# A change to a kernel

A Trainium2 kernel in Tile for eight cores. Each change is traced through the code before it is run; then its result is given, and at the end why.

## The inputs

From the reference program:

~~~python
kernel_name = 'mk_seq_postln_d1_jaxref_r8_caba97'
~~~

The reference program's inputs, by name, type and shape, before any split over the cores:

~~~text
L0_attn_x: bfloat16 [8, 256, 128]
L0_attn_gamma: bfloat16 [128]
L0_attn_beta: bfloat16 [128]
L0_attn_w_qkv: bfloat16 [384, 128]
L0_ffn_wq: bfloat16 [128, 128]
L0_ffn_wk: bfloat16 [32, 128]
L0_ffn_wv: bfloat16 [32, 128]
L0_ffn_wo: bfloat16 [128, 128]
L0_ffn_q_gain: bfloat16 [16]
L0_ffn_k_gain: bfloat16 [4]
L0_ffn_fc_s1: bfloat16 [8, 128, 64]
L0_ffn_fc_s2: bfloat16 [8, 512, 64]
L0_ffn_fc_mix: bfloat16 [8, 512, 128]
L0_ffn_fc_logits: bfloat16 [8]
L0_ffn_pj_s1: bfloat16 [8, 512, 64]
L0_ffn_pj_s2: bfloat16 [8, 128, 64]
L0_ffn_pj_mix: bfloat16 [8, 128, 512]
L0_ffn_pj_logits: bfloat16 [8]
~~~

## The kernel

This version passes the check below.

~~~python
import math
import ml_dtypes
import numpy as np
import concourse.bass as bass
from concourse import mybir
from concourse.libnrt import PhysicalAddress, get_dma_mask_from_physical
BF = mybir.dt.bfloat16
F32 = mybir.dt.float32
U32 = mybir.dt.uint32
ALU = mybir.AluOpType
ACT = mybir.ActivationFunctionType
AX = mybir.AxisListType
ET = mybir.EngineType
LN_EPS = 1e-5
EPS = 1e-6
ISQ8 = 8.0 ** -0.5
def input_shard_spec():
    return {"L0_attn_x": (("core_a", "core_b", "hbm"), None, None)}
def _consts():
    p = np.arange(128)
    maskj = (((p[:, None] // 8) % 4) == np.arange(4)[None, :]).astype(np.float64)
    t = np.arange(256, dtype=np.float32)
    inv = 1.0 / 10000.0 ** (np.arange(0, 8, 2, dtype=np.float32) / 8)
    fr = np.outer(t, inv).astype(np.float32)
    cos, sin = np.cos(fr), np.sin(fr)
    cs = np.concatenate([cos, cos, sin, sin], axis=1)
    cs = cs.reshape(2, 128, 16).transpose(1, 0, 2).reshape(128, 32)
    cf = np.concatenate([cs, maskj], axis=1).astype(np.float32)
    return np.ascontiguousarray(cf)
def _bc(ap, pos, n):
    u = ap.unsqueeze(pos)
    shape = list(u.shape)
    shape[pos] = n
    return u.broadcast_to(shape)
def kernel(tc, ins, outs):
    nc = tc.nc
    out = outs[0]
    x = ins["L0_attn_x"]
    V, S, G, T, SP = nc.vector, nc.scalar, nc.gpsimd, nc.tensor, nc.sync
    cf_d = nc.inline_tensor(_consts(), name="cf_const")
    with (
        tc.sbuf_pool(name="sb", bufs=1) as sb,
        tc.psum_pool(name="pm", bufs=1) as pm,
    ):
        uid = [0]
        def st(shape, dt=BF, name=None):
            uid[0] += 1
            return sb.tile(shape, dt, name=f"{name or 't'}_{uid[0]}")
        BUFS = {"sc": 4, "mid": 2, "w": 1, "po": 1}
        def pt_(tag, shape, dt=F32):
            uid[0] += 1
            return pm.tile(shape, dt, name=f"{tag}_{uid[0]}", tag=tag, bufs=BUFS[tag])
        cf = st([128, 36], F32, "cf")
        xall = st([128, 2, 128], BF, "x")
        xt = [xall[:, t] for t in range(2)]
        wqkv = st([128, 3, 128], BF, "wqkv")
        w2n = st([128, 128], BF, "w2n")
        w2kv = st([64, 128], BF, "w2kv")
        won = st([128, 128], BF, "won")
        gb = st([128, 2], BF, "gb")
        gains = st([128, 20], BF, "gains")
        lg = st([128, 2, 8], BF, "lg")
        ident = st([128, 128], BF, "ident")[:]
        causal = st([128, 128], BF, "causal")[:]
        maskf = cf[:, 32:36]
        ln_eps = st([128, 1], F32, "eps")
        vaug = [st([128, 16, 9], BF, f"va{t}") for t in range(2)]
        vaug2 = [st([128, 4, 9], BF, f"vb{t}") for t in range(2)]
        qp = [st([128, 20, 32], BF, f"qp{t}") for t in range(2)]
        names = ("fc", "pj")
        nin = {"fc": 2, "pj": 8}
        nt_in = {"fc": 1, "pj": 4}
        nt_out = {"fc": 4, "pj": 1}
        S1 = {n: st([128, nt_in[n], 128], BF, f"s1{n}") for n in names}
        S2 = {n: [st([128, nt_out[n], 128], BF, f"s2{n}") for _ in range(2)] for n in names}
        WM = {n: [st([128, nt_out[n], nin[n] * 64], BF, f"wm{n}") for _ in range(2)] for n in names}
        D = [st([128, 24, 64], BF, f"D{k}") for k in range(2)]
        mine = st([128, 2, 128], BF, "mine")
        every = st([128, 8, 2, 128], BF, "every")
        with tc.manual_schedule(engines={ET.PE, ET.Activation, ET.DVE, ET.Pool, ET.SP}):
            SP.dma_start(xall[:], x[0].rearrange("(t p) e -> p t e", p=128))
            SP.dma_start(wqkv[:], ins["L0_attn_w_qkv"].rearrange("(c p) e -> p c e", p=128))
            for i, n in enumerate(("L0_ffn_fc_logits", "L0_ffn_pj_logits")):
                SP.dma_start(lg[:, i, :], _bc(ins[n][:], 0, 128))
            SP.dma_start(cf[:], cf_d[:, :])
            S.dma_start(gb[:, 0:1], ins["L0_attn_gamma"][:].unsqueeze(1))
            S.dma_start(gb[:, 1:2], ins["L0_attn_beta"][:].unsqueeze(1))
            S.preload_act_table_set("natural_log_exp_and_others")
            G.memset(ident, 0.0)
            G.affine_select(out=ident, in_=ident, pattern=[[-1, 128]], compare_op=ALU.not_equal,
                            fill=1.0, base=0, channel_multiplier=1)
            G.dma_start(w2n[:], ins["L0_ffn_wq"][:, :])
            G.dma_start(w2kv[0:32, :], ins["L0_ffn_wk"][:, :])
            G.dma_start(w2kv[32:64, :], ins["L0_ffn_wv"][:, :])
            G.memset(causal, 1.0)
            G.affine_select(out=causal, in_=causal, pattern=[[1, 128]], compare_op=ALU.is_ge,
                            fill=0.0, base=0, channel_multiplier=-1)
            G.dma_start(gains[:, 0:16], _bc(ins["L0_ffn_q_gain"][:], 0, 128))
            G.dma_start(gains[:, 16:20], _bc(ins["L0_ffn_k_gain"][:], 0, 128))
            G.dma_start(won[:], ins["L0_ffn_wo"][:, :])
            V.memset(ln_eps[:], LN_EPS)
            for v in vaug + vaug2:
                V.memset(v[:], 1.0)
            for v in qp:
                V.memset(v[:], 0.0)
            for n in names:
                for k in range(2):
                    V.memset(S2[n][k][:], 0.0)
            mv1 = st([128, 2, 2], F32, "mv")
            bs1 = [st([128, 6], F32, "bs") for _ in range(2)]
            for t in range(2):
                V.bn_stats(bs1[t][:], xt[t])
            for t in range(2):
                V.bn_aggr(mv1[:, t], bs1[t][:])
            ln1 = st([128, 2], F32, "ln1")
            rs1 = st([128, 2], F32, "rs1")
            S.activation(ln1[:], mv1[:, :, 1], ACT.Ln, bias=ln_eps[:])
            S.activation(rs1[:], ln1[:], ACT.Exp, scale=-0.5)
            wT = st([128, 3, 128], BF, "wT")
            pw3 = pt_("w", [128, 3, 128], BF)
            for c in range(3):
                T.transpose(pw3[:, c, :], wqkv[:, c, :], ident)
            S.copy(wT[:], pw3[:])
            xn = [st([128, 128], BF, f"xn{t}") for t in range(2)]
            xnT = [st([128, 128], BF, f"xnT{t}") for t in range(2)]
            psx = [pt_("sc", [128, 128], BF) for _ in range(2)]
            for t in range(2):
                V.tensor_scalar(xn[t][:], xt[t], mv1[:, t, 0:1], rs1[:, t : t + 1], ALU.subtract, ALU.mult)
                T.transpose(psx[t][:], xn[t][:], ident)
            top = st([128, 2, 8], F32, "top")
            idx = st([128, 2, 8], U32, "idx")
            lgf = st([128, 2, 8], F32, "lgf")
            V.tensor_copy(lgf[:], lg[:])
            for t in range(2):
                V.tensor_scalar(xnT[t][:], psx[t][:], gb[:, 0:1], gb[:, 1:2], ALU.mult, ALU.add)
            for i in (1, 0):
                V.max(top[:, i, :], lgf[:, i, :])
            for i in (1, 0):
                V.max_index(idx[:, i, :], top[:, i, :], lgf[:, i, :])
            e2 = st([128, 2, 2], F32, "e2")
            V.tensor_tensor(e2[:], top[:, :, 0:2], _bc(top[:, :, 0], 2, 2), ALU.subtract)
            def vload(E, i, k):
                return E.value_load(idx[0:1, i, k : k + 1], min_val=0, max_val=7)
            def load_bank(i, k, r, parts):
                n = names[i]
                if "w" in parts:
                    SP.dma_start(
                        WM[n][k][:],
                        ins[f"L0_ffn_{n}_mix"][bass.ds(r, 1)].rearrange("b (t p) e -> p (b t) e", p=128),
                    )
                if "1" in parts:
                    SP.dma_start(
                        S1[n][:, :, bass.ts(k, 64)],
                        ins[f"L0_ffn_{n}_s1"][bass.ds(r, 1)].rearrange("b (t p) e -> p (b t) e", p=128),
                    )
                if "2" in parts:
                    s2v = ins[f"L0_ffn_{n}_s2"][bass.ds(r, 1)].rearrange("b (t a p) e -> a p (b t) e", a=2, p=64)
                    for a in range(2):
                        SP.dma_start(S2[n][k][64 * a : 64 * a + 64, :, bass.ts(a, 64)], s2v[a])
            rp = [vload(SP, 1, k) for k in range(2)]
            for k in range(2):
                load_bank(1, k, rp[k], "w")
            rf = [vload(SP, 0, k) for k in range(2)]
            for k in range(2):
                load_bank(0, k, rf[k], "w2")
            for k in range(2):
                load_bank(0, k, rf[k], "1")
            for k in range(2):
                load_bank(1, k, rp[k], "12")
            qbd = [st([128, 4, 128], BF, f"qbd{t}") for t in range(2)]
            kT = [st([128, 128], BF, f"kT{t}") for t in range(2)]
            pqa = [pt_("mid", [128, 2, 128]) for _ in range(2)]
            pqb = [pt_(("w", "po")[t], [128, 128]) for t in range(2)]
            pv_ = pt_("sc", [128, 2, 128])
            for t in range(2):
                T.matmul(pqa[t][:, 0, :], lhsT=wT[:, 0, :], rhs=xnT[t][:], start=True, stop=True)
                T.matmul(pqa[t][:, 1, :], lhsT=wT[:, 1, :], rhs=xnT[t][:], start=True, stop=True)
                T.matmul(pqb[t][:], lhsT=wT[:, 0, :], rhs=xnT[t][:], start=True, stop=True)
            for t in range(2):
                T.matmul(pv_[:, t, :], lhsT=xnT[t][:], rhs=wT[:, 2, :], start=True, stop=True)
            def qk_evac(t):
                V.tensor_tensor(qbd[t][:, 0:2], _bc(pqa[t][:, 0, :], 1, 2), _bc(maskf[:, 0:2], 2, 128), ALU.mult)
                for j in (2, 3):
                    S.activation(qbd[t][:, j, :], pqb[t][:], ACT.Copy, scale=maskf[:, j : j + 1])
                V.tensor_copy(kT[t][:], pqa[t][:, 1, :])
            def v_evac():
                for t in range(2):
                    V.tensor_copy(vaug[t][:, :, 0:8], pv_[:, t, :].rearrange("p (h d) -> p h d", d=8))
            qk2 = [st([128, 5, 128], BF, f"qk2{t}") for t in range(2)]
            q2 = [v[:, 0:4] for v in qk2]
            k2 = [v[:, 4] for v in qk2]
            x2T = [st([128, 128], BF, f"x2T{t}") for t in range(2)]
            po_all = pt_("po", [128, 2, 16, 9])
            half = [(0, 0, g) for g in range(4)] + [(1, 1, g) for g in range(4)] + [(1, 0, g) for g in range(4)]
            UN = [(a, t, kt, g) for a in range(2) for (t, kt, g) in half]
            sct, pt = {}, {}
            def score(n):
                a, t, kt, g = UN[n]
                K, q, k = ((32, qbd, kT), (8, q2, k2))[a]
                sct[n] = pt_("sc", [128, 4, 128])
                T.matmul(
                    sct[n][:], lhsT=k[kt][32 * g : 32 * g + K, :], rhs=q[t][32 * g : 32 * g + K, :, :],
                    start=True, stop=True, tile_position=(32 * g, 0),
                )
            def ex(n):
                pt[n] = st([128, 4, 128], BF, "p")
                S.activation(pt[n][:], sct[n][:], ACT.Exp, scale=ISQ8)
            def mask(n, E=V):
                if E is V:
                    V.tensor_tensor(pt[n][:], pt[n][:], _bc(causal, 1, 4), ALU.mult)
                else:
                    G.affine_select(
                        out=pt[n][:], in_=pt[n][:], pattern=[[0, 4], [1, 128]],
                        compare_op=ALU.is_ge, fill=0.0, base=0, channel_multiplier=-1,
                    )
            def pv(n):
                a, t, kt, g = UN[n]
                for j in range(4):
                    h = 4 * g + j
                    v = vaug2[kt][:, g, :] if a else vaug[kt][:, h, :]
                    ns = [n] if t == 0 else [n - 4, n]
                    for i, m in enumerate(ns):
                        mk = UN[m][2]
                        v = vaug2[mk][:, g, :] if a else vaug[mk][:, h, :]
                        T.matmul(
                            po_all[:, t, h, :], lhsT=pt[m][:, j, :], rhs=v,
                            start=(i == 0), stop=(i == len(ns) - 1),
                        )
            def norm(t):
                rc = st([128, 16], F32, "rc")
                V.reciprocal(rc[:], po_all[:, t, :, 8])
                o = st([128, 16, 8], BF, "o")
                V.tensor_tensor(o[:], po_all[:, t, :, 0:8], _bc(rc[:], 2, 8), ALU.mult)
                return o[:].rearrange("p h d -> p (h d)")
            wc = st([128, 352], BF, "wc")
            cx = {}
            cmean = st([128, 2], F32, "cm")
            def prep_wc_s():
                junk = st([128, 128], BF, "junk")
                for i, (w, n) in enumerate(((w2n, 128), (w2kv, 64))):
                    S.activation(junk[:n], w[:], ACT.Copy, scale=1.0 / 128, accum_out=cmean[:n, i : i + 1])
            def prep_wc_a():
                for i, (k, w, n) in enumerate((("q", w2n, 128), ("kv", w2kv, 64))):
                    cx[k] = st([128, 128], BF, "cw")
                    V.tensor_scalar(cx[k][:n], w[:], cmean[:n, i : i + 1], None, ALU.subtract)
            def prep_wc_b():
                pq = pt_("w", [128, 192], BF)
                T.transpose(pq[:, 0:128], cx["q"][:], ident)
                T.transpose(pq[:, 128:192], cx["kv"][:64], ident[:64, :64])
                cx["p"] = pq
            def prep_wc_c():
                pq = cx["p"]
                V.tensor_copy(
                    wc[:, 0:128].rearrange("p (j g d) -> p j g d", j=4, g=4),
                    pq[:, 0:128].rearrange("p (g j d) -> p j g d", j=4, g=4),
                )
                V.tensor_copy(wc[:, 128:160], pq[:, 128:160])
                V.tensor_copy(wc[:, 320:352], pq[:, 160:192])
            def prep_wc_r():
                wv_ = wc[:, 0:160].rearrange("p (s h d) -> p s h d", h=2, d=4)
                wr_ = wc[:, 160:320].rearrange("p (s h d) -> p s h d", h=2, d=4)
                G.tensor_copy(wr_[:, :, 0, :], wv_[:, :, 1, :])
                G.tensor_scalar(wr_[:, :, 1, :], wv_[:, :, 0, :], -1.0, None, ALU.mult)
            tab = [st([128, 2, 20, 8], F32, "tab") for _ in range(2)]
            gsg = st([128, 20], F32, "gsg")
            def prep_tab(t):
                if t == 0:
                    G.tensor_copy(
                        gsg[:, 0:16].rearrange("p (j g) -> p j g", j=4),
                        gains[:, 0:16].rearrange("p (g j) -> p j g", j=4),
                    )
                    G.tensor_copy(gsg[:, 16:20], gains[:, 16:20])
                for i in range(2):
                    G.tensor_tensor(
                        tab[t][:, i], _bc(gsg[:], 2, 8),
                        _bc(cf[:, t * 16 + i * 8 : t * 16 + i * 8 + 8], 1, 20), ALU.mult,
                    )
            cc_ = st([128, 3], F32, "cc")
            def coef_b():
                sm = st([128, 2], F32, "sm")
                ii = st([128, 2], U32, "ii")
                V.tensor_reduce(sm[:], e2[:], AX.X, ALU.add)
                V.tensor_scalar(ii[:], idx[:, 0, 0:2], 1, None, ALU.bitwise_and)
                V.reciprocal(sm[:], sm[:])
                odd = st([128, 2], F32, "odd")
                ccol = st([128, 2], F32, "ccol")
                for k in range(2):
                    pk = slice(64 * k, 64 * k + 64)
                    V.tensor_tensor(ccol[pk, :], e2[pk, :, k], sm[pk, :], ALU.mult)
                    V.tensor_copy(odd[pk, 1:2], ii[pk, k : k + 1])
                V.tensor_tensor(cc_[:, 1:2], odd[:, 1:2], ccol[:, 0:1], ALU.mult)
                V.tensor_tensor(cc_[:, 0:1], ccol[:, 0:1], cc_[:, 1:2], ALU.subtract)
                V.tensor_copy(cc_[:, 2:3], ccol[:, 1:2])
            def evac(E, dst, src):
                (V.tensor_copy if E is V else S.copy)(dst, src)
            woT = st([128, 128], BF, "woT")
            A = [st([128, 128], BF, f"A{d}") for d in range(2)]
            T2f = st([128, 2, 512], BF, "T2f")
            Wfc = st([128, 512], BF, "Wfc")
            WoFc = st([128, 512], BF, "WoFc")
            s1T = st([128, 512], BF, "s1T")
            T2p = st([128, 8, 128], BF, "T2p")
            Wpj = st([128, 4, 128], BF, "Wpj")
            wp = {}
            def roll(k, h):
                if h == 0:
                    wp["r", k] = vload(G, 1, k)
                src = WM["pj"][k][:, 0].rearrange("p (d g) -> p g d", g=8)
                G.tensor_copy(D[k][:, bass.ds((16, 8)[h] - wp["r", k], 8), :], src)
            def wo_pe():
                wp["wo"] = pt_("w", [128, 128], BF)
                T.transpose(wp["wo"][:], won[:], ident)
            def a_pe():
                wp["a"] = pt_("w", [128, 128], BF)
                T.transpose(wp["a"][:], S1["fc"][:, 0, :], ident)
            def a_ev(E):
                for d in range(2):
                    V.tensor_scalar(A[d][:], wp["a"][:], cc_[:, d : d + 1], None, ALU.mult)
            def t2f_pe(g, ts=range(4)):
                if ts[0] == 0:
                    wp["t", g] = pt_("w", [128, 512])
                p2 = wp["t", g]
                for t in ts:
                    for k in range(2):
                        T.matmul(
                            p2[64 * k : 64 * k + 64, bass.ts(t, 128)],
                            lhsT=WM["fc"][k][:, t, :].rearrange("p (d g) -> p g d", g=2)[:, g, :],
                            rhs=S2["fc"][k][:, t, :], start=True, stop=True, tile_position=(0, 64 * k),
                        )
            def wfc_pe():
                wp["f"] = pt_("w", [128, 512])
                for d in range(2):
                    for g in range(2):
                        T.matmul(
                            wp["f"][64 * g : 64 * g + 64, :], lhsT=A[d][:, bass.ts(g, 64)],
                            rhs=T2f[:, (g + d) % 2, :], start=(d == 0), stop=(d == 1), tile_position=(0, 64 * g),
                        )
            def wofc_pe():
                wp["of"] = pt_("w", [128, 512])
                T.matmul(wp["of"][:], lhsT=won[:], rhs=Wfc[:], start=True, stop=True)
            def s1p_pe():
                wp["s1"] = pt_("w", [128, 512], BF)
                for t in range(4):
                    T.transpose(wp["s1"][:, bass.ts(t, 128)], S1["pj"][:, t, :], ident)
            def s1p_ev():
                V.tensor_scalar(s1T[:], wp["s1"][:], cc_[:, 2:3], None, ALU.mult)
            def t2p_pe(h):
                p2 = wp["p", h] = pt_("w", [128, 4, 128])
                for g in range(4):
                    for k in range(2):
                        T.matmul(
                            p2[64 * k : 64 * k + 64, g, :], lhsT=D[k][:, 8 + 4 * h + g, :],
                            rhs=S2["pj"][k][:, 0, :], start=True, stop=True, tile_position=(0, 64 * k),
                        )
            def wpj_pe():
                pw = wp["pj"] = pt_("w", [128, 4, 128])
                for g in range(8):
                    T.matmul(
                        pw[64 * (g % 2) : 64 * (g % 2) + 64, g // 2, :],
                        lhsT=s1T[:, bass.ts(g, 64)], rhs=T2p[:, g, :], start=True, stop=True,
                        tile_position=(0, 64 * (g % 2)),
                    )
            c = [dict(), dict()]
            def ch_T0(t):
                c[t]["ps"] = pt_("mid", [128, 128])
                T.matmul(c[t]["ps"][:], lhsT=xt[t], rhs=ident, start=True, stop=False)
            def ch_T1(t):
                T.matmul(c[t]["ps"][:], lhsT=c[t]["o"], rhs=ident, start=False, stop=True)
            def ch_y(t, E):
                yT = c[t]["yT"] = st([128, 128], BF, "yT")
                y = c[t]["y"] = st([128, 128], BF, "y")
                if E is V:
                    evac(V, yT[:], c[t]["ps"][:])
                V.tensor_tensor(y[:], c[t]["o"], xt[t], ALU.add)
                if E is not V:
                    evac(E, yT[:], c[t]["ps"][:])
                bs = st([128, 6], F32, "bs")
                mv = c[t]["mv"] = st([128, 2], F32, "mv")
                V.bn_stats(bs[:], y[:])
                V.bn_aggr(mv[:], bs[:])
            def ch_pp(t):
                c[t]["pa"] = pt_("mid", [128, 160])
                T.matmul(c[t]["pa"][:], lhsT=c[t]["yT"][:], rhs=wc[:, 0:160], start=True, stop=True)
                c[t]["pp"] = pt_("mid", [128, 352])
                T.matmul(c[t]["pp"][:], lhsT=c[t]["yT"][:], rhs=wc[:], start=True, stop=True)
            def ch_u(t):
                ms = c[t]["ms"] = st([128, 22], F32, "ms")
                u1 = c[t]["u1"] = st([128, 1], F32, "u1")
                v = c[t]["mv"][:, 1:2]
                V.tensor_scalar(u1[:], v, EPS * (1 + EPS), EPS * EPS * LN_EPS, ALU.mult, ALU.add)
                V.tensor_scalar(ms[:, 20:21], v, 1 - EPS * EPS, EPS * LN_EPS * (1 - EPS), ALU.mult, ALU.add)
                V.tensor_scalar(ms[:, 21:22], v, 1 - EPS * (1 + EPS), LN_EPS * (1 - EPS * EPS), ALU.mult, ALU.add)
            def p3(ap):
                return ap.rearrange("p (s d) -> p s d", d=8)
            def ch_sq(t):
                c[t]["sq"] = st([128, 20, 8], F32, "sq")
                S.activation(c[t]["sq"][:], p3(c[t]["pa"][:]), ACT.Square, scale=ISQ8)
            def ch_t1(t):
                c[t]["t1"] = st([128, 20, 8], F32, "t1")
                V.tensor_tensor(c[t]["t1"][:], p3(c[t]["pp"][:, 0:160]), tab[t][:, 0], ALU.mult)
            def ch_red(t):
                V.tensor_reduce(c[t]["ms"][:, 0:20], c[t]["sq"][:], AX.X, ALU.add)
            def ch_ln(t):
                rr = c[t]["rr"] = st([128, 22], F32, "rr")
                S.activation(rr[:], c[t]["ms"][:], ACT.Ln, bias=c[t]["u1"][:])
            def ch_exp(t):
                rr = c[t]["rr"]
                S.activation(rr[:], rr[:], ACT.Exp, scale=-0.5)
            def ch_t2(t):
                t2 = st([128, 20, 8], F32, "t2")
                V.tensor_tensor(t2[:], p3(c[t]["pp"][:, 160:320]), tab[t][:, 1], ALU.mult)
                V.tensor_tensor(c[t]["t1"][:], c[t]["t1"][:], t2[:], ALU.add)
            def ch_qp(t):
                V.tensor_tensor(qp[t][:, :, 0:8], c[t]["t1"][:], _bc(c[t]["rr"][:, 0:20], 2, 8), ALU.mult)
            def ch_vb(t):
                V.tensor_scalar(vaug2[t][:, :, 0:8], p3(c[t]["pp"][:, 320:352]),
                                c[t]["rr"][:, 20:21], None, ALU.mult)
            def ch_tr(t):
                p = c[t]["pt"] = pt_("mid", [128, 5, 128], BF)
                for s in (4, 0, 1, 2, 3):
                    T.transpose(p[:, s, :], qp[t][:, 4 * s : 4 * s + 4, :].rearrange("p a b -> p (a b)"), ident)
            def ch_ev(t):
                p = c[t]["pt"]
                V.tensor_copy(qk2[t][:], p[:])
            def x2_a(t):
                xx = c[t]["xx"] = st([128, 128], BF, "x2")
                V.tensor_scalar(xx[:], c[t]["y"][:], c[t]["mv"][:, 0:1], c[t]["rr"][:, 21:22],
                                ALU.subtract, ALU.mult)
            def x2_b(t):
                c[t]["px"] = pt_("w", [128, 128], BF)
                T.transpose(c[t]["px"][:], c[t]["xx"][:], ident)
            def x2_c(t):
                V.tensor_copy(x2T[t][:], c[t]["px"][:])
            f = [dict(), dict()]
            def f_T(t):
                f[t]["ps"] = pt_("w", [128, 128], BF)
                T.transpose(f[t]["ps"][:], f[t]["o"], ident)
                f[t]["yT"] = st([128, 128], BF, "y2T")
                V.tensor_copy(f[t]["yT"][:], f[t]["ps"][:])
            def f_h(t):
                yT = f[t]["yT"]
                if t:
                    pa, pb = pt_("sc", [128, 2, 128]), pt_("sc", [128, 2, 128])
                    f[t]["ph"] = (pa[:], pb[:])
                    dst = [pa[:, 0], pa[:, 1], pb[:, 0], pb[:, 1]]
                    f[t]["px"] = pt_("sc", [128, 128])
                    f[t]["pj"] = pt_("mid", [128, 128])
                else:
                    pa = pt_("mid", [128, 4, 128])
                    f[t]["ph"] = (pa[:],)
                    dst = [pa[:, i] for i in range(4)]
                    f[t]["px"] = pt_("mid", [128, 128])
                px = f[t]["px"]
                for i in range(4):
                    cs = bass.ts(i, 128)
                    T.matmul(dst[i], lhsT=Wfc[:, cs], rhs=x2T[t][:], start=True, stop=False)
                    T.matmul(dst[i], lhsT=WoFc[:, cs], rhs=yT[:], start=False, stop=True)
                T.matmul(px[:], lhsT=x2T[t][:], rhs=ident, start=True, stop=False)
                T.matmul(px[:], lhsT=yT[:], rhs=woT[:], start=False, stop=True)
            def f_r(t):
                ph, px = f[t]["ph"], f[t]["px"]
                hs = f[t]["hs"] = st([128, 4, 128], BF, "hs")
                hr = st([128, 4, 128], BF, "hr")
                n = 2 if t else 4
                V.tensor_scalar(hr[:, 0:n], ph[0], 0.0, None, ALU.max)
                V.tensor_tensor(hs[:, 0:n], hr[:, 0:n], hr[:, 0:n], ALU.mult)
                if t:
                    S.activation(hr[:, 2:4], ph[1], ACT.Relu)
                    S.activation(hs[:, 2:4], hr[:, 2:4], ACT.Square)
                ss = f[t]["ss"] = st([128, 1], F32, "ss")
                sqj = st([128, 128], F32, "sqj")
                x3 = f[t]["x3"] = st([128, 128], F32, "x3")
                S.activation(sqj[:], px[:], ACT.Square, accum_out=ss[:])
                S.copy(x3[:], px[:])
                V.tensor_scalar(ss[:], ss[:], 1.0 / 128, EPS, ALU.mult, ALU.add)
                V.reciprocal(ss[:], ss[:])
            def f_p(t):
                if t == 0:
                    f[t]["pj"] = pt_("mid", [128, 128])
                pj, hs = f[t]["pj"], f[t]["hs"]
                for i in range(4):
                    T.matmul(pj[:], lhsT=hs[:, i, :], rhs=Wpj[:, i, :], start=(i == 0), stop=(i == 3))
                x4 = f[t]["x4"] = st([128, 128], F32, "x4")
                V.scalar_tensor_tensor(x4[:], pj[:], f[t]["ss"][:], f[t]["x3"][:], ALU.mult, ALU.add)
                bs = st([128, 6], F32, "bs")
                mv = f[t]["mv"] = st([128, 2], F32, "mv")
                V.bn_stats(bs[:], x4[:])
                V.bn_aggr(mv[:], bs[:])
            def f_n(t):
                rs = st([128, 2], F32, "rs")
                mv = f[t]["mv"]
                S.activation(rs[:, 0:1], mv[:, 1:2], ACT.Ln, bias=ln_eps[:])
                S.activation(rs[:, 1:2], rs[:, 0:1], ACT.Exp, scale=-0.5)
                V.tensor_scalar(mine[:, t, :], f[t]["x4"][:], mv[:, 0:1], rs[:, 1:2], ALU.subtract, ALU.mult)
            prep_wc_s()
            S.activation(e2[:], e2[:], ACT.Exp)
            prep_wc_a()
            qk_evac(0)
            qk_evac(1)
            v_evac()
            prep_wc_b()
            prep_wc_c()
            for n in range(4):
                score(n)
            prep_tab(0)
            prep_wc_r()
            ch_T0(0)
            wo_pe()
            coef_b()
            ex(0); ex(1)
            mask(0); mask(1)
            score(4); score(5); pv(0); pv(1)
            ex(2); mask(2); ex(3); mask(3)
            evac(V, woT[:], wp["wo"][:])
            score(6); score(7); pv(2); pv(3)
            ex(4); mask(4, G); ex(5); mask(5, G)
            c[0]["o"] = norm(0)
            score(8); score(9); ch_T1(0)
            ex(6); mask(6, G); ex(7); mask(7, G)
            prep_tab(1); roll(0, 0); roll(0, 1); roll(1, 0); roll(1, 1)
            ch_y(0, V)
            score(10); score(11)
            ch_pp(0)
            ex(8); ch_u(0)
            ex(9); ch_sq(0); ch_t1(0); ch_red(0)
            pv(8); pv(9)
            ex(10); ch_ln(0); ch_t2(0); a_pe(); a_ev(V); pv(10)
            t2f_pe(0)
            ex(11); ch_exp(0); evac(S, T2f[:, 0], wp["t", 0][:])
            ch_qp(0); ch_vb(0)
            pv(11); ch_T0(1)
            c[1]["o"] = norm(1)
            ch_tr(0)
            ch_T1(1)
            t2f_pe(1, (0, 1))
            ch_ev(0)
            ch_y(1, S)
            ch_pp(1)
            for n in range(12, 16):
                score(n)
            t2f_pe(1, (2, 3))
            ch_u(1)
            ch_sq(1); ch_t1(1); ch_red(1)
            ex(12); ch_ln(1); ch_t2(1); mask(12)
            ex(13); ch_exp(1); mask(13); ch_qp(1);
            evac(S, T2f[:, 1], wp["t", 1][:])
            ch_vb(1); ex(14); mask(14); ex(15)
            wfc_pe()
            ch_tr(1)
            ch_ev(1)
            mask(15)
            pv(12); pv(13); pv(14); pv(15)
            for n in range(16, 20):
                score(n)
            evac(S, Wfc[:], wp["f"][:])
            f[0]["o"] = norm(0)
            wofc_pe()
            x2_a(0); evac(V, WoFc[:], wp["of"][:])
            x2_b(0); x2_c(0)
            f_T(0)
            s1p_pe(); s1p_ev()
            ex(16); mask(16, G); ex(17); mask(17, G)
            score(20); score(21)
            f_h(0)
            x2_a(1)
            t2p_pe(0)
            evac(V, T2p[:, 0:4], wp["p", 0][:])
            ex(18); mask(18, G); ex(19); mask(19, G)
            score(22); score(23)
            t2p_pe(1)
            evac(V, T2p[:, 4:8], wp["p", 1][:])
            ex(20); ex(21); f_r(0)
            wpj_pe()
            evac(V, Wpj[:], wp["pj"][:])
            pv(20); pv(21)
            x2_b(1); x2_c(1)
            ex(22); pv(22); ex(23); pv(23)
            f[1]["o"] = norm(1)
            f_p(0)
            f_T(1)
            f_h(1)
            f_n(0)
            f_r(1)
            f_p(1)
            f_n(1)
        with tc.collective(replica_groups=[list(range(8))], shared_outs=[every[:]], sems=1) as cc:
            (recv,) = cc.sems
            for arm in tc.SwitchCoreId([ET.Pool, ET.SP, ET.Activation], n=512):
                rank = arm.logical % 8
                base = arm.pa.phys - arm.pa.pnc
                peers = {}
                for q in range(8):
                    pa = PhysicalAddress.from_phys(base + q, node_id=arm.pa.node_id)
                    peers[pa.to_logical() % 8] = pa
                if rank:
                    dst = peers[0]
                    mask = get_dma_mask_from_physical(arm.pa.phys, dst.phys)
                    cc.remote_dma(
                        every[:, rank], mine[:], remote_sem=recv, pid=dst.pnc,
                        routing_id=dst.rid, dma_engine_mask=mask,
                    )
                else:
                    inc = sum(
                        bin(get_dma_mask_from_physical(peers[r].phys, arm.pa.phys)).count("1")
                        for r in range(1, 8)
                    )
                    cc.wait_entry_barrier(synchronizes=[every[:]])
                    SP.dma_start(out[0].rearrange("(t p) e -> p t e", p=128), mine[:])
                    cc.wait_inc(recv, inc, acquire=[every[:]])
                    for t, E in enumerate((SP, S)):
                        E.dma_start(
                            out[1:8, 128 * t : 128 * t + 128, :].rearrange("r p e -> p r e"),
                            every[:, 1:8, t, :],
                        )
~~~

## The check

Each version is built for the chip and then run in the instruction-level simulator with its race detector on. The run must end, and the outputs must be finite and agree with the reference within bounds. A version can fail by a data race, a semaphore race, a deadlock, NaN or inf, wrong values, a read of memory that it has not written, or a refusal by the build. The simulator fills memory that was never written with NaN and refuses most reads of bytes that still belong to an earlier tile. Tile gives a tile its slot at its first write; tiles of one tag take their slots in the order in which the code first writes them, while other ready work may be reordered; a deadlock over slots is found when the kernel is built.

## Change 1, to the kernel above

~~~diff
--- before.py
+++ after.py
@@ -74,17 +74,17 @@
         S1 = {n: st([128, nt_in[n], 128], BF, f"s1{n}") for n in names}
         S2 = {n: [st([128, nt_out[n], 128], BF, f"s2{n}") for _ in range(2)] for n in names}
         WM = {n: [st([128, nt_out[n], nin[n] * 64], BF, f"wm{n}") for _ in range(2)] for n in names}
-        D = [st([128, 24, 64], BF, f"D{k}") for k in range(2)]
+        S2n = [st([128, 4, 64], BF, "s2n") for _ in range(2)]
         mine = st([128, 2, 128], BF, "mine")
         every = st([128, 8, 2, 128], BF, "every")
         with tc.manual_schedule(engines={ET.PE, ET.Activation, ET.DVE, ET.Pool, ET.SP}):
             SP.dma_start(xall[:], x[0].rearrange("(t p) e -> p t e", p=128))
             SP.dma_start(wqkv[:], ins["L0_attn_w_qkv"].rearrange("(c p) e -> p c e", p=128))
+            SP.dma_start(cf[:], cf_d[:, :])
+            G.dma_start(gb[:, 0:1], ins["L0_attn_gamma"][:].unsqueeze(1))
+            G.dma_start(gb[:, 1:2], ins["L0_attn_beta"][:].unsqueeze(1))
             for i, n in enumerate(("L0_ffn_fc_logits", "L0_ffn_pj_logits")):
-                SP.dma_start(lg[:, i, :], _bc(ins[n][:], 0, 128))
-            SP.dma_start(cf[:], cf_d[:, :])
-            S.dma_start(gb[:, 0:1], ins["L0_attn_gamma"][:].unsqueeze(1))
-            S.dma_start(gb[:, 1:2], ins["L0_attn_beta"][:].unsqueeze(1))
+                S.dma_start(lg[:, i, :], _bc(ins[n][:], 0, 128))
             S.preload_act_table_set("natural_log_exp_and_others")
             G.memset(ident, 0.0)
             G.affine_select(out=ident, in_=ident, pattern=[[-1, 128]], compare_op=ALU.not_equal,
@@ -103,9 +103,8 @@
                 V.memset(v[:], 1.0)
             for v in qp:
                 V.memset(v[:], 0.0)
-            for n in names:
-                for k in range(2):
-                    V.memset(S2[n][k][:], 0.0)
+            for k in range(2):
+                V.memset(S2["fc"][k][:], 0.0)
             mv1 = st([128, 2, 2], F32, "mv")
             bs1 = [st([128, 6], F32, "bs") for _ in range(2)]
             for t in range(2):
@@ -121,24 +120,24 @@
             for c in range(3):
                 T.transpose(pw3[:, c, :], wqkv[:, c, :], ident)
             S.copy(wT[:], pw3[:])
+            top = st([128, 2, 8], F32, "top")
+            idx = st([128, 2, 8], U32, "idx")
+            lgf = st([128, 2, 8], F32, "lgf")
+            V.tensor_copy(lgf[:], lg[:])
+            for i in (1, 0):
+                V.max(top[:, i, :], lgf[:, i, :])
+            for i in (1, 0):
+                V.max_index(idx[:, i, :], top[:, i, :], lgf[:, i, :])
+            e2 = st([128, 2, 2], F32, "e2")
+            V.tensor_tensor(e2[:], top[:, :, 0:2], _bc(top[:, :, 0], 2, 2), ALU.subtract)
             xn = [st([128, 128], BF, f"xn{t}") for t in range(2)]
             xnT = [st([128, 128], BF, f"xnT{t}") for t in range(2)]
             psx = [pt_("sc", [128, 128], BF) for _ in range(2)]
             for t in range(2):
                 V.tensor_scalar(xn[t][:], xt[t], mv1[:, t, 0:1], rs1[:, t : t + 1], ALU.subtract, ALU.mult)
                 T.transpose(psx[t][:], xn[t][:], ident)
-            top = st([128, 2, 8], F32, "top")
-            idx = st([128, 2, 8], U32, "idx")
-            lgf = st([128, 2, 8], F32, "lgf")
-            V.tensor_copy(lgf[:], lg[:])
             for t in range(2):
                 V.tensor_scalar(xnT[t][:], psx[t][:], gb[:, 0:1], gb[:, 1:2], ALU.mult, ALU.add)
-            for i in (1, 0):
-                V.max(top[:, i, :], lgf[:, i, :])
-            for i in (1, 0):
-                V.max_index(idx[:, i, :], top[:, i, :], lgf[:, i, :])
-            e2 = st([128, 2, 2], F32, "e2")
-            V.tensor_tensor(e2[:], top[:, :, 0:2], _bc(top[:, :, 0], 2, 2), ALU.subtract)
             def vload(E, i, k):
                 return E.value_load(idx[0:1, i, k : k + 1], min_val=0, max_val=7)
             def load_bank(i, k, r, parts):
@@ -154,19 +153,29 @@
                         ins[f"L0_ffn_{n}_s1"][bass.ds(r, 1)].rearrange("b (t p) e -> p (b t) e", p=128),
                     )
                 if "2" in parts:
-                    s2v = ins[f"L0_ffn_{n}_s2"][bass.ds(r, 1)].rearrange("b (t a p) e -> a p (b t) e", a=2, p=64)
-                    for a in range(2):
-                        SP.dma_start(S2[n][k][64 * a : 64 * a + 64, :, bass.ts(a, 64)], s2v[a])
+                    s2v = ins[f"L0_ffn_{n}_s2"][bass.ds(r, 1)].rearrange("b (t p) e -> p (b t) e", p=128)
+                    if n == "fc":
+                        SP.dma_start(S2n[k][:], s2v)
+                    else:
+                        SP.dma_start(S2[n][k][:].rearrange("p t (a e) -> p t a e", a=2), _bc(s2v, 2, 2))
             rp = [vload(SP, 1, k) for k in range(2)]
             for k in range(2):
-                load_bank(1, k, rp[k], "w")
+                load_bank(1, k, rp[k], "w2")
             rf = [vload(SP, 0, k) for k in range(2)]
             for k in range(2):
                 load_bank(0, k, rf[k], "w2")
             for k in range(2):
+                load_bank(1, k, rp[k], "1")
+            for k in range(2):
                 load_bank(0, k, rf[k], "1")
-            for k in range(2):
-                load_bank(1, k, rp[k], "12")
+            def s2_diag(n):
+                for k in range(2):
+                    for a in range(2):
+                        pa = slice(64 * a, 64 * a + 64)
+                        if n == "fc":
+                            G.tensor_copy(S2[n][k][pa, :, bass.ts(a, 64)], S2n[k][pa])
+                        else:
+                            G.memset(S2[n][k][pa, :, 64 - 64 * a : 128 - 64 * a], 0.0)
             qbd = [st([128, 4, 128], BF, f"qbd{t}") for t in range(2)]
             kT = [st([128, 128], BF, f"kT{t}") for t in range(2)]
             pqa = [pt_("mid", [128, 2, 128]) for _ in range(2)]
@@ -302,23 +311,30 @@
             T2p = st([128, 8, 128], BF, "T2p")
             Wpj = st([128, 4, 128], BF, "Wpj")
             wp = {}
-            def roll(k, h):
-                if h == 0:
-                    wp["r", k] = vload(G, 1, k)
-                src = WM["pj"][k][:, 0].rearrange("p (d g) -> p g d", g=8)
-                G.tensor_copy(D[k][:, bass.ds((16, 8)[h] - wp["r", k], 8), :], src)
+            T2x = st([128, 16, 128], BF, "T2x")
+            def t2p_ev(E, h):
+                evac(E, T2x[:, 4 * h : 4 * h + 4], wp["p", h][:])
+            def t2p_dbl(h):
+                G.tensor_copy(T2x[:, 8 + 4 * h : 12 + 4 * h], T2x[:, 4 * h : 4 * h + 4])
+            def t2p_roll():
+                for k in range(2):
+                    pk = slice(64 * k, 64 * k + 64)
+                    SP.dma_start(T2p[pk], T2x[pk, bass.ds(rp[k], 8), :])
             def wo_pe():
                 wp["wo"] = pt_("w", [128, 128], BF)
                 T.transpose(wp["wo"][:], won[:], ident)
-            def a_pe():
-                wp["a"] = pt_("w", [128, 128], BF)
+            def a_pe(tag="w"):
+                wp["a"] = pt_(tag, [128, 128], BF)
                 T.transpose(wp["a"][:], S1["fc"][:, 0, :], ident)
             def a_ev(E):
                 for d in range(2):
-                    V.tensor_scalar(A[d][:], wp["a"][:], cc_[:, d : d + 1], None, ALU.mult)
-            def t2f_pe(g, ts=range(4)):
+                    if E is V:
+                        V.tensor_scalar(A[d][:], wp["a"][:], cc_[:, d : d + 1], None, ALU.mult)
+                    else:
+                        S.activation(A[d][:], wp["a"][:], ACT.Copy, scale=cc_[:, d : d + 1])
+            def t2f_pe(g, ts=range(4), tag="w"):
                 if ts[0] == 0:
-                    wp["t", g] = pt_("w", [128, 512])
+                    wp["t", g] = pt_(tag, [128, 512])
                 p2 = wp["t", g]
                 for t in ts:
                     for k in range(2):
@@ -327,8 +343,8 @@
                             lhsT=WM["fc"][k][:, t, :].rearrange("p (d g) -> p g d", g=2)[:, g, :],
                             rhs=S2["fc"][k][:, t, :], start=True, stop=True, tile_position=(0, 64 * k),
                         )
-            def wfc_pe():
-                wp["f"] = pt_("w", [128, 512])
+            def wfc_pe(tag="w"):
+                wp["f"] = pt_(tag, [128, 512])
                 for d in range(2):
                     for g in range(2):
                         T.matmul(
@@ -338,18 +354,21 @@
             def wofc_pe():
                 wp["of"] = pt_("w", [128, 512])
                 T.matmul(wp["of"][:], lhsT=won[:], rhs=Wfc[:], start=True, stop=True)
-            def s1p_pe():
-                wp["s1"] = pt_("w", [128, 512], BF)
+            def s1p_pe(tag="w"):
+                wp["s1"] = pt_(tag, [128, 512], BF)
                 for t in range(4):
                     T.transpose(wp["s1"][:, bass.ts(t, 128)], S1["pj"][:, t, :], ident)
-            def s1p_ev():
-                V.tensor_scalar(s1T[:], wp["s1"][:], cc_[:, 2:3], None, ALU.mult)
+            def s1p_ev(E):
+                if E is V:
+                    V.tensor_scalar(s1T[:], wp["s1"][:], cc_[:, 2:3], None, ALU.mult)
+                else:
+                    S.activation(s1T[:], wp["s1"][:], ACT.Copy, scale=cc_[:, 2:3])
             def t2p_pe(h):
                 p2 = wp["p", h] = pt_("w", [128, 4, 128])
                 for g in range(4):
                     for k in range(2):
                         T.matmul(
-                            p2[64 * k : 64 * k + 64, g, :], lhsT=D[k][:, 8 + 4 * h + g, :],
+                            p2[64 * k : 64 * k + 64, g, :], lhsT=WM["pj"][k][:, 0, :].rearrange("p (d g) -> p g d", g=8)[:, 4 * h + g, :],
                             rhs=S2["pj"][k][:, 0, :], start=True, stop=True, tile_position=(0, 64 * k),
                         )
             def wpj_pe():
@@ -426,11 +445,11 @@
                 xx = c[t]["xx"] = st([128, 128], BF, "x2")
                 V.tensor_scalar(xx[:], c[t]["y"][:], c[t]["mv"][:, 0:1], c[t]["rr"][:, 21:22],
                                 ALU.subtract, ALU.mult)
-            def x2_b(t):
-                c[t]["px"] = pt_("w", [128, 128], BF)
+            def x2_b(t, tag="w"):
+                c[t]["px"] = pt_(tag, [128, 128], BF)
                 T.transpose(c[t]["px"][:], c[t]["xx"][:], ident)
-            def x2_c(t):
-                V.tensor_copy(x2T[t][:], c[t]["px"][:])
+            def x2_c(t, E=V):
+                evac(E, x2T[t][:], c[t]["px"][:])
             f = [dict(), dict()]
             def f_T(t):
                 f[t]["ps"] = pt_("w", [128, 128], BF)
@@ -492,95 +511,98 @@
                 S.activation(rs[:, 0:1], mv[:, 1:2], ACT.Ln, bias=ln_eps[:])
                 S.activation(rs[:, 1:2], rs[:, 0:1], ACT.Exp, scale=-0.5)
                 V.tensor_scalar(mine[:, t, :], f[t]["x4"][:], mv[:, 0:1], rs[:, 1:2], ALU.subtract, ALU.mult)
+            S.activation(e2[:], e2[:], ACT.Exp)
             prep_wc_s()
-            S.activation(e2[:], e2[:], ACT.Exp)
             prep_wc_a()
             qk_evac(0)
             qk_evac(1)
             v_evac()
             prep_wc_b()
-            prep_wc_c()
             for n in range(4):
                 score(n)
+            prep_wc_c()
+            coef_b()
             prep_tab(0)
             prep_wc_r()
+            s2_diag("pj")
+            prep_tab(1)
             ch_T0(0)
             wo_pe()
-            coef_b()
             ex(0); ex(1)
             mask(0); mask(1)
             score(4); score(5); pv(0); pv(1)
             ex(2); mask(2); ex(3); mask(3)
             evac(V, woT[:], wp["wo"][:])
             score(6); score(7); pv(2); pv(3)
+            t2p_pe(0)
             ex(4); mask(4, G); ex(5); mask(5, G)
             c[0]["o"] = norm(0)
             score(8); score(9); ch_T1(0)
+            t2p_ev(V, 0)
             ex(6); mask(6, G); ex(7); mask(7, G)
-            prep_tab(1); roll(0, 0); roll(0, 1); roll(1, 0); roll(1, 1)
+            t2p_dbl(0); s2_diag("fc")
             ch_y(0, V)
             score(10); score(11)
+            t2p_pe(1)
             ch_pp(0)
+            t2p_ev(V, 1); t2p_dbl(1); t2p_roll()
             ex(8); ch_u(0)
             ex(9); ch_sq(0); ch_t1(0); ch_red(0)
             pv(8); pv(9)
-            ex(10); ch_ln(0); ch_t2(0); a_pe(); a_ev(V); pv(10)
-            t2f_pe(0)
-            ex(11); ch_exp(0); evac(S, T2f[:, 0], wp["t", 0][:])
+            ex(10); ch_ln(0); ch_t2(0); pv(10)
+            ex(11); ch_exp(0)
+            pv(11); ch_T0(1)
             ch_qp(0); ch_vb(0)
-            pv(11); ch_T0(1)
             c[1]["o"] = norm(1)
+            x2_a(0)
+            t2f_pe(0); evac(S, T2f[:, 0], wp["t", 0][:])
+            ch_T1(1)
             ch_tr(0)
-            ch_T1(1)
-            t2f_pe(1, (0, 1))
+            x2_b(0, "sc"); a_pe("sc"); s1p_pe("sc")
+            ch_y(1, S)
+            x2_c(0, S); a_ev(S)
             ch_ev(0)
-            ch_y(1, S)
             ch_pp(1)
+            ch_sq(1)
+            s1p_ev(S)
             for n in range(12, 16):
                 score(n)
-            t2f_pe(1, (2, 3))
+            t2f_pe(1)
             ch_u(1)
-            ch_sq(1); ch_t1(1); ch_red(1)
-            ex(12); ch_ln(1); ch_t2(1); mask(12)
-            ex(13); ch_exp(1); mask(13); ch_qp(1);
+            ch_t1(1); ch_red(1)
+            ex(12); ch_ln(1); ch_exp(1); ch_t2(1)
             evac(S, T2f[:, 1], wp["t", 1][:])
-            ch_vb(1); ex(14); mask(14); ex(15)
+            ch_qp(1); mask(12); ch_vb(1)
+            ex(13); mask(13)
+            ch_tr(1)
             wfc_pe()
-            ch_tr(1)
             ch_ev(1)
-            mask(15)
-            pv(12); pv(13); pv(14); pv(15)
+            ex(14); mask(14); evac(S, Wfc[:], wp["f"][:]); ex(15); mask(15)
+            x2_a(1)
             for n in range(16, 20):
                 score(n)
-            evac(S, Wfc[:], wp["f"][:])
+            wofc_pe()
+            evac(S, WoFc[:], wp["of"][:])
+            pv(12); pv(13); pv(14); pv(15)
+            ex(16); mask(16, G); ex(17); mask(17, G)
             f[0]["o"] = norm(0)
-            wofc_pe()
-            x2_a(0); evac(V, WoFc[:], wp["of"][:])
-            x2_b(0); x2_c(0)
-            f_T(0)
-            s1p_pe(); s1p_ev()
-            ex(16); mask(16, G); ex(17); mask(17, G)
             score(20); score(21)
-            f_h(0)
-            x2_a(1)
-            t2p_pe(0)
-            evac(V, T2p[:, 0:4], wp["p", 0][:])
+            wpj_pe()
+            evac(V, Wpj[:], wp["pj"][:])
             ex(18); mask(18, G); ex(19); mask(19, G)
             score(22); score(23)
-            t2p_pe(1)
-            evac(V, T2p[:, 4:8], wp["p", 1][:])
-            ex(20); ex(21); f_r(0)
-            wpj_pe()
-            evac(V, Wpj[:], wp["pj"][:])
-            pv(20); pv(21)
+            f_T(0)
+            f_h(0)
             x2_b(1); x2_c(1)
+            ex(20); pv(20); ex(21); pv(21)
+            f_r(0)
             ex(22); pv(22); ex(23); pv(23)
             f[1]["o"] = norm(1)
-            f_p(0)
             f_T(1)
             f_h(1)
+            f_p(0)
+            f_r(1)
             f_n(0)
-            f_r(1)
             f_p(1)
             f_n(1)
         with tc.collective(replica_groups=[list(range(8))], shared_outs=[every[:]], sems=1) as cc:
~~~

### Trace

1. Inventory, in diff order.
 - `D` goes; `S2n` (two [128,4,64] bf16) comes.
 - `cf` moves up on SP; `gb` moves to the Pool queue, `lg` to the ACT queue.
 - The `S2["pj"]` memsets go.
 - The top-k block on V moves ahead of `xn`.
 - `load_bank` part "2" is rewritten, bank loads are reordered, and `s2_diag` is new.
 - `roll` becomes `T2x` with `t2p_ev`, `t2p_dbl` and `t2p_roll`.
 - `a_pe`, `t2f_pe`, `wfc_pe`, `s1p_pe` and `x2_b` take a tag; `a_ev`, `s1p_ev` and `x2_c` may run on S.
 - `t2p_pe` reads `WM["pj"]` directly.
 - The main sequence is reordered, with tags w, sc and mid affected.

2. Space. `D` took 2·24·64·2 = 6144 bytes per partition. `T2x` takes 16·128·2 = 4096 and `S2n` 2·4·64·2 = 1024, so use falls by 1024 bytes.

3. Is `S2["pj"]` fully written without its memset? The source view is [128,1,64], and `_bc(s2v, 2, 2)` makes it [128,1,2,64]. The destination `"p t (a e) -> p t a e"` has that same shape, so the DMA fills all 128 columns. `G.memset(S2[n][k][pa, :, 64 - 64 * a : 128 - 64 * a], 0.0)` clears columns 64..127 on partitions 0..63 (a=0) and 0..63 on partitions 64..127 (a=1). What remains is the old block diagonal, since partition 64a+p held row 64a+p before too. Each destination element is named once; only the source repeats.

4. `S2["fc"]` is still zeroed by V, then Pool copies `S2n[k][pa]`, [64,4,64], into columns 64a..64a+63. The source row is t·128+64a+p, as before. `s2_diag("pj")` is written before `t2p_pe(0)`, and `s2_diag("fc")` before `t2f_pe(0)`, so Tile sees the writers of both reads.

5. Does the roll keep its direction? Before, `D` copies began at 16−r and 8−r, so D[8+g] held source group (g+r) mod 8. Now `t2p_pe` uses unrolled group 4h+g. `t2p_ev` fills T2x 0..3 and 4..7; `t2p_dbl` fills 8..11 and 12..15. `T2x[pk, bass.ds(rp[k], 8), :]` gives T2p[g] = T2x[r+g], group (r+g) mod 8. With r=0 it reads 0..7, with r=3 it reads 3..10, and with r=7 it reads 7..14, inside 16. `rp[k]` is `vload(SP, 1, k)`: the same pj index, loaded on the engine that issues the DMA. Rows 64k..64k+63 belong to bank k on both sides. The values agree.

6. Who orders the roll DMA? The Trainium skill's DMA page says that only the full completion count proves the data landed; Tile supplies those waits from the tile accesses. Writers of T2x (V and Pool) come earlier in the code, and the reader `wpj_pe` of T2p comes later. The offset is along the free axis, and the partition slice is static.

7. Operand rules. Pool touches only SBUF: `S2`, `S2n` and `T2x`. PSUM `wp["p", h]` is evacuated by V. The S forms, `S.activation(A[d][:], wp["a"][:], ACT.Copy, scale=...)` and its `s1T` twin, read bf16 PSUM and write SBUF with an fp32 [128,1] scale. `t2p_pe`'s lhsT is [128,64] with step 8, and its output is one 2 KiB bank. `cc_` is written by `coef_b`, which now comes before all of these.

8. Tag w, one slot: can PE wait for ever? The order is pw3, pqb[0], prep pq, wo, t2p0, t2p1, t2f0, t2f1, wfc, wofc, wpj, f_T0, x2_b(1), f_T(1).
 - Prep pq waits for S in `qk_evac(0)`, which needs no later PE work.
 - wo waits for `prep_wc_c`, now written after scores 0..3; V reaches it after `v_evac`, and its input was already issued on PE.
 - t2p0 waits for the woT evacuation, which follows masks 2 and 3. These need scores 2 and 3, issued earlier.
 - t2p1 waits for `t2p_ev(V, 0)`. V reaches it after `norm(0)`, needing `pv(0..3)`, all before.
 - t2f0 waits for `t2p_ev(V, 1)`; t2f1 and wfc wait for S evacuations that follow their own producers.
 - wofc waits for S `Wfc`, placed after `ex(14)`; score 14 is earlier on PE.
 - wpj waits for S `WoFc`, placed after `ex(15)`. f_T0 waits for V `Wpj`, placed after `norm(0)`, whose `pv(12..15)` are earlier. No cycle.

9. Tag sc, four slots, with three intruders after score 11. x2_b(0), a and s1p take the slots of scores 8, 9 and 10, freed by `ex(8..10)`. Score 12 takes score 11's. Scores 13, 14 and 15 need `x2_c(0, S)`, `a_ev(S)` and `s1p_ev(S)`. Does S reach the last one? Its queue there is evac T2f0, yT of `ch_y(1, S)`, x2_c, a_ev, `ch_sq(1)`, `s1p_ev`. `ch_sq(1)` needs `ch_pp(1)`, which PE issues before score 12. It does. At the start, psx0, psx1, pv_ and score 0 fill the four; scores 1..3 wait for the `xnT` evacuations and `v_evac`, which lie earlier on V.

10. Tag mid, two slots: pqa0, pqa1, ps0, pa0, pp0, ps1, tr0, pa1, pp1, tr1, then f_h(0)'s pa and px. pp0 needs ps0's V evacuation, written before `ch_pp(0)`. ps1 needs `ch_sq(0)`; tr0 needs pp0's last reader `ch_vb(0)`, before `norm(1)` on V. pa1 needs S's yT and pp1 needs `ch_ev(0)`, on different engines, each with producers already issued. tr1 needs `ch_sq(1)`. f_h(0) needs `ch_vb(1)` and `ch_ev(1)`.

11. `f_h(1)` now precedes `f_p(0)`, so pj of t=1 is created before pj of t=0. Is a slot held by an unwritten tile? The slot comes at first write: `f_p(0)` writes first, after `f_r(0)` reads the old pair, and `f_p(1)` writes later. f_h(1)'s three sc tiles take slots freed by `ex(20..22)`, already on S ahead of that point.

12. Remaining order on S and V. `ch_ln(1)` after `ex(12)` needs `ch_u(1)` and `ch_red(1)`, which V runs without waiting for `ex(12)`; `mask(12)` comes after `ch_qp(1)`. `x2_a(0)` follows `ch_exp(0)`, and `x2_a(1)` follows `ch_exp(1)`. `f_n(0)` follows `f_r(1)` on S; V's later wait is on S work whose matmuls are issued. No reversed pair appears.

13. PSUM accumulation. `ch_T0(0)` leaves its group open while t2p0 runs, and `ch_T0(1)` while t2f0 runs. The skill's PSUM page says a first matmul clears bits across its own bank; w and mid are different banks, so both partial sums survive.

14. Weighing. The riskiest new access is the register-offset DMA from `T2x`, closed by its doubled 16 groups and by `rp[k]` coming from SP. The sc intruders rank next, closed by `ch_pp(1)` preceding score 12. Nothing found fails on any schedule, so the forecast is that the version passes, with residual doubt on the builder's handling of the broadcast and dynamic patterns.

Verdict before the run: it passes the check (chance of passing: 87 in 100).

### Result

The version passed the check.

## Why change 1 passed

A near version read memory that it had not written, or went out of bounds:

~~~text
concourse.bass_interp.WorkerFailure: Worker process crashed during simulation: 1 (exit code 1), 2 (exit code 1), 3 (exit code 1), 4 (exit code 1), 5 (exit code 1), 6 (exit code 1), 7 (exit code 1), 8 (exit code 1)
Worker 1 raised RuntimeError: Attempt to read data for sbuf tensor s2fc_21_120 (id: 26) accessed memory that's partially uninitialized
(The other workers' errors are in this exception's `raised`, and on stderr.)
~~~

From that version to this one (the hunks that bear on the fault; 8 others are left out):

~~~diff
--- before.py
+++ after.py
@@ -104,4 +104,6 @@
             for v in qp:
                 V.memset(v[:], 0.0)
+            for k in range(2):
+                V.memset(S2["fc"][k][:], 0.0)
             mv1 = st([128, 2, 2], F32, "mv")
             bs1 = [st([128, 6], F32, "bs") for _ in range(2)]
~~~

The easiest place to break was the `S2["fc"]` tiles. `s2_diag("fc")` copies `S2n[k][pa]` only into columns 64a..64a+63 of partitions 64a..64a+63, half of each tile. `t2f_pe` then reads `rhs=S2["fc"][k][:, t, :]`, all 128 partitions and all 128 columns. The other half has one writer: `V.memset(S2["fc"][k][:], 0.0)`, written before the copies, which Tile orders after it.

The near version lacks that memset loop. The printed hunk does not touch `s2_diag`, and the 8 hunks left out are said not to bear on the fault, so its copies are taken to be the same. Its message names `s2fc_21_120`, "partially uninitialized". Counting `st` calls, 21 is the first `S2["fc"]` tile, k = 0, in agreement. The message does not name the reading instruction; `t2f_pe` is the only printed reader of that tile. The deciding rule comes from the check and the message: a matmul's read of bytes never written, as in `t2f_pe`, is refused.

`S2["pj"]` needs no memset: its broadcast DMA fills all 128 columns, then `G.memset` zeroes the off-diagonal blocks. In the kernel before the change, the loop `for n in names` zeroed both kinds. The near version was not run on a chip.

The trace in hindsight. Step 4 decided it with "still zeroed by V", though it did not add that `t2f_pe` reads the off-diagonal half, and step 14 ranked the `T2x` DMA as riskier. Recounted: 6144 − 4096 − 1024 = 1024 bytes saved; the largest offset, 7, reads `T2x` groups 7..14 of 16; the w, sc and mid slot orders match the code. The pass settles, for the build and the simulator, the broadcast and register-offset patterns left open in step 14, and the absence of a slot deadlock.

To carry over. When a full-tile zeroing is narrowed and a tile is then filled by blocks, compare the union of its remaining writers with the whole range the matmul reads, separately for each tile the old loop covered.
